# A change to a kernel

A Trainium2 kernel in raw Bass. Each change is traced through the code before it is run; then its result is given, and at the end why.

## The inputs

The reference program's inputs, by name, type and shape:

~~~text
x: float32 [3125, 96]
src: int32 [103125]
dst: int32 [103125]
edge_attr_32: float32 [103125, 32]
L0_gnn_W: float32 [3, 96, 96]
L0_gnn_att_src: float32 [3, 4, 24]
L0_gnn_att_dst: float32 [3, 4, 24]
L0_gnn_bias: float32 [3, 96]
L1_gnn_W1: float32 [96, 96]
L1_gnn_b1: float32 [96]
L1_gnn_W2: float32 [96, 96]
L1_gnn_b2: float32 [96]
L1_gnn_gamma: float32 [96]
L1_gnn_beta: float32 [96]
L1_gnn_eps: float32 [1]
L2_gnn_qW: float32 [96, 96]
L2_gnn_kW: float32 [96, 96]
L2_gnn_vW: float32 [96, 96]
L3_gnn_We: float32 [32, 96]
L3_gnn_be: float32 [96]
L3_gnn_W1: float32 [96, 96]
L3_gnn_b1: float32 [96]
L3_gnn_W2: float32 [96, 96]
L3_gnn_b2: float32 [96]
L3_gnn_gamma: float32 [96]
L3_gnn_beta: float32 [96]
~~~

## The kernel

This version passes the check below. Parts that the changes do not touch are left out, as marked.

~~~python
import math
import concourse.bass as bass
from concourse import mybir
from contextlib import ExitStack, nullcontext
N, D, E, ED, HEADS, LAYERS = 3125, 96, 103125, 32, 4, 3
DH = D // HEADS
P = 128
NT = -(-N // P)
NP = NT * P
NFULL = N // P
NREST = N - NFULL * P
ET = -(-E // P)
EREST = E - (P - 1) * ET
G = 13
NG = ET // G
BT = 5
NB = NT // BT
BW = BT * P
HW = BW // 2
VW = 32
VC = DH + 1
# ... lines 22 to 27 left out
SORTED_TILES = -(-(ET + NT) // TB) * TB
# ... lines 29 to 31 left out
T_CHUNKS = -(-ET // P)
# ... lines 33 to 35 left out
ZF = 5000
# ... lines 37 to 42 left out
AX = mybir.AxisListType
def bcast_rows(ap, n):
    return ap.unsqueeze(0).to_broadcast([n, ap.shape[0]])
class Chain:
    def __init__(self, eng, sem, base=0):
        self.eng, self.sem, self.base, self.n = eng, sem, base, 0
# ... lines 49 to 52 left out
def wait(eng, sem, value):
    if not isinstance(value, int) or value > 0:
        eng.wait_ge(sem, value)
# ... lines 56 to 63 left out
def program(nc, a, out):
    ctx = ExitStack()
    with ctx:
        sb = lambda n, s, d=f32: ctx.enter_context(nc.sbuf_tensor(n, s, d))
        counts = [nc.dram_tensor(f"counts{w}", [NP * NP + P, 1], u16) for w in range(2)]
        log_counts = nc.dram_tensor("log_counts", [NP, NP], f32)
        xtab = nc.dram_tensor("xtab", [NP, D], f32)
        halves_rows = [c[0:NP * NP, :].rearrange("(r c) o -> r (c o)", c=NP) for c in counts]
        edges = {"slot": nc.dram_tensor("edge_slot", [P, ET], i32), "ends": nc.dram_tensor("edge_ends", [P, ET, 2], f32),
                 "base": nc.dram_tensor("slot_base", [T_CHUNKS * P, NT], f32), "column": nc.dram_tensor("tile_column", [T_CHUNKS * P, 1], i32),
                 "sorted": nc.dram_tensor("sorted_edges", [SORTED_GROUPS * GROUP_ROWS, RW], f32)}
        x = sb("x", [P, NT, D])
        ident = sb("ident", [P, P])
        y = sb("y", [P, NT, D])
        with ExitStack() as c2:
            sb2 = lambda n, s, d=f32: c2.enter_context(nc.sbuf_tensor(n, s, d))
            hx = sb2("hx", [P, NT, HEADS, VW])
            att = sb2("att", [P, NT, 2 * HEADS])
            src_row = sb2("src_row", [P, HEADS, NP])
            wext = sb2("wext", [D, D + 2 * HEADS])
            arow = sb2("arow", [D, 2, D])
            def project(layer, cur):
                with ExitStack() as c3:
                    xT = c3.enter_context(nc.sbuf_tensor(f"xT{layer}", [D, NP], f32))
                    gat_project(nc, a, layer, cur, ident, xT, hx, wext, arow, att)
                    source_rows(nc, f"sr{layer}", xT, wext, src_row)
            def project_first(xT, block, entry):
                projected = gat_project(nc, a, 0, x, ident, xT, hx, wext, arow, att, block, entry)
                rows_kept = source_rows(nc, "sr0", xT, wext, src_row, block, projected)
                def psum_free(eng):
                    for sem, value in (projected, rows_kept):
                        eng.wait_ge(sem, value)
                return psum_free
            begin(nc, a, x, ident, wext, arow, counts, edges, project_first)
            make_tables(nc, ident, halves_rows, log_counts)
            for layer in range(LAYERS):
                if layer:
                    project(layer, y)
                gat_attend(nc, a, layer, ident, hx, att, src_row, log_counts, y, edges)
        layer_norm(nc, "n0", x, y)
        xT = sb("xT", [D, NP])
        transpose_and_project(nc, "t1", x, ident, xT)
        gin_pool(nc, a, x, xT, halves_rows)
        mlp_norm(nc, a, "L1_gnn", ident, xT, y)
        layer_norm(nc, "n1", x, y)
        with ExitStack() as c2:
            hx = c2.enter_context(nc.sbuf_tensor("hx2", [P, NT, HEADS, VW], f32))
            dot_attend(nc, a, x, ident, xT, hx, log_counts, y)
        layer_norm(nc, "n2", x, y)
        edge_messages(nc, a, x, y, xtab, ident, edges)
        transpose_and_project(nc, "gs", y, ident, xT)
        mlp_norm(nc, a, "L3_gnn", ident, xT, y)
        layer_norm(nc, "n3", x, y)
        store(nc, x, out)
def load_gat_weights(sp, a, layer, wext, arow, loaded):
    sp.dma_start(wext[:, 0:D], a["L0_gnn_W"][layer]).then_inc(loaded, 16)
    for k, name in enumerate(("L0_gnn_att_src", "L0_gnn_att_dst")):
        sp.dma_start(arow[:, k, :], bcast_rows(a[name][layer].rearrange("h c -> (h c)"), D)).then_inc(loaded, 16)
def begin(nc, a, x, ident, wext, arow, counts, edges, project):
    ctx = ExitStack()
    with ctx:
        ctx.enter_context(nc.cleanup_on_exit())
        sb = lambda n, s, d=f32: ctx.enter_context(nc.sbuf_tensor("pl" + n, s, d))
        sem = lambda n: nc.alloc_semaphore("st" + n)
        zeros = sb("zeros", [P, ZF], u16)
        unused_row = sb("unused_row", [P, TB, RW])
        src_i, dst_i, block_i, local_i, part_i = (sb(n, [P, ET], i32) for n in ("src_i", "dst_i", "block_i", "local_i", "part_i"))
        cell, block_f, slot_f = (sb(n, [P, ET]) for n in ("cell", "block_f", "slot_f"))
        ends = sb("ends", [P, ET, 2])
        earlier, before, ones = (sb(n, [P, P], bf16) for n in ("earlier", "before", "ones"))
        xT = sb("xT", [D, NP])
        cell_slot = sb("cell_slot", [P, 2, G], i32)
        cell_add = sb("cell_add", [P, 2, G], u16)
        nlow, first, moved = (sb(n, [P, G]) for n in ("nlow", "first", "moved"))
        spare_i, spare = sb("spare_i", [P, 1], i32), sb("spare", [P, 1])
        same = sb("same", [P, G, P], bf16)
        member = sb("member", [P, ET, NT], bf16)
        block_id = sb("block_id", [P, NT])
        tile_id = sb("tile_id", [P, T_CHUNKS])
        block_step = sb("block_step", [P, NT - 1])
        hist = sb("hist", [P, T_CHUNKS, NT], bf16)
        tiles_f, tiles_i = sb("tiles_f", [P, NT]), sb("tiles_i", [P, NT], i32)
        PAD = 16
        scan = sb("scan", [P, 2, PAD + NT])
        first_tile = sb("first_tile", [P, NT])
        base = sb("base", [P, T_CHUNKS, NT])
        past = sb("past", [P, T_CHUNKS, NT - 1])
        column_f, column_i = sb("column_f", [P, T_CHUNKS]), sb("column_i", [P, T_CHUNKS], i32)
        base_row = sb("base_row", [P, 2, RANK_T, NT])
# ... lines 153 to 159 stand in the diff
            sem(n) for n in ("members_made", "counted", "hist_kept", "summed", "base_made", "base_stored", "rank_ready", "rank_used", "slots_made", "stored"))
        row_loaded = [sem(f"row_loaded{k}") for k in range(2)]
        pieces = [(t, min(RANK_T, ET - t)) for t in range(0, ET, RANK_T)]
# ... lines 163 to 168 stand in the diff
                load_gat_weights(sp, a, 0, wext, arow, loaded)
                sp.wait_ge(x_padded, 1)
                sp.dma_start(x[:, 0:NFULL, :], a["x"][0:NFULL * P, :].rearrange("(t p) d -> p t d", p=P)).then_inc(loaded, 16)
                sp.dma_start(x[0:NREST, NFULL, :], a["x"][NFULL * P:N, :]).then_inc(loaded, 16)
                sp.wait_ge(padded, 2)
                for ap, t in ((a["src"], src_i), (a["dst"], dst_i)):
                    for lo, hi in ((0, 112), (112, P - 1)):
# ... lines 176 to 186 stand in the diff
                    sp.dma_start(sorted_groups[g], unused_row[:].rearrange("p k w -> p (k w)")).then_inc(rows_cleared, 16)
                sp.wait_ge(base_made, 1)
                sp.dma_start(edges["base"][:, :].rearrange("(c p) b -> p c b", p=P), base[:]).then_inc(base_stored, 16)
                sp.wait_ge(base_stored, 16)
                for n, (t, m) in enumerate(pieces):
                    if n >= 2:
                        sp.wait_ge(rank_used, n - 1)
                    sp.dma_start(base_row[:, n % 2, 0:m, :].rearrange("p t b -> p (t b)"),
                                 bcast_rows(edges["base"][t:t + m, :].rearrange("t b -> (t b)"), P)).then_inc(row_loaded[n % 2], 16)
                sp.wait_ge(base_made, 2)
                sp.dma_start(edges["column"][:, :].rearrange("(p c) o -> p (c o)", p=P), column_i[:]).then_inc(stored, 16)
                sp.wait_ge(slots_made, 1)
                sp.dma_start(edges["ends"][:, :, :], ends[:]).then_inc(stored, 16)
                sp.dma_start(edges["slot"][:, :], block_i[:]).then_inc(stored, 16)
                sp.wait_ge(stored, 48)
                sp.wait_ge(rows_cleared, 16 * SORTED_GROUPS)
            @block.gpsimd
            def _(pool):
                nc.gpsimd.memset(ident[:], 0.0).then_inc(const_made, 1)
                nc.gpsimd.memset(before[:], 1.0).then_inc(const_made, 1)
                nc.gpsimd.memset(earlier[:], 1.0).then_inc(const_made, 1)
                pool.wait_ge(const_made, 3)
                nc.gpsimd.affine_select(out=ident[:], in_=ident[:], compare_op=ALU.not_equal, fill=1.0, base=0, pattern=[[-1, P]], channel_multiplier=1)
                nc.gpsimd.affine_select(out=before[:], in_=before[:], compare_op=ALU.is_gt, fill=0.0, base=0, pattern=[[1, P]], channel_multiplier=-1)
                nc.gpsimd.affine_select(out=earlier[:], in_=earlier[:], compare_op=ALU.is_gt, fill=0.0, base=0, pattern=[[-1, P]], channel_multiplier=1)
                nc.gpsimd.iota(spare_i[:, 0:1], pattern=[[0, 1]], base=NP * NP, channel_multiplier=1)
                nc.gpsimd.iota(block_id[:], pattern=[[1, NT]], base=0, channel_multiplier=0, allow_small_or_imprecise_dtypes=True)
                nc.gpsimd.iota(tile_id[:], pattern=[[1, T_CHUNKS]], base=0, channel_multiplier=T_CHUNKS, allow_small_or_imprecise_dtypes=True)
                nc.gpsimd.memset(ones[:], 1.0).then_inc(consts_ready, 1)
            @block.vector
            def _(dve):
                nc.vector.memset(x[:, NFULL, :], 0.0).then_inc(x_padded, 1)
                for t in (src_i, dst_i):
                    nc.vector.memset(t[96:P, :], NP - 1).then_inc(padded, 1)
                nc.vector.memset(zeros[:], 0.0).then_inc(zeros_set, 1)
                nc.vector.memset(hist[:], 0.0)
                nc.vector.memset(scan[:], 0.0)
                nc.vector.memset(block_step[:], float(D))
                nc.vector.memset(unused_row[:], 0.0).then_inc(row_cleared, 1)
                dve.wait_ge(row_cleared, 1)
                nc.vector.memset(unused_row[:, :, ED:ED + 1], -1.0).then_inc(row_made, 1)
            def entry(eng):
                eng.wait_ge(consts_ready, 1)
                eng.wait_ge(loaded, 16 * LOADS)
# ... lines 231 to 251 stand in the diff
                def count(g):
                    if g:
                        pe.wait_ge(rows_free, g)
                    else:
                        pe.wait_ge(cells_made, 1)
                    for j in range(G):
                        last = nc.tensor.transpose(rows[:, j * P:(j + 1) * P], cell[:, g * G + j:g * G + j + 1].to_broadcast([P, P]), ident[:])
                    last.then_inc(rows_ready, 1)
                def histogram():
                    pe.wait_ge(members_made, 1)
                    for c in range(T_CHUNKS):
                        m = min(P, ET - c * P)
                        for b in range(NT):
                            last = nc.tensor.matmul(psH[0:m, c * NT + b:c * NT + b + 1], member[:, c * P:c * P + m, b], ones[:, 0:1], start=True, stop=True)
                    last.then_inc(counted, 1)
                def prefix():
                    pe.wait_ge(hist_kept, 1)
                    for c in range(T_CHUNKS):
                        nc.tensor.matmul(psB[:, c * NT:(c + 1) * NT], before[:], hist[:, c, :], start=True, stop=(c == 0))
                        for e in range(c):
                            nc.tensor.matmul(psB[:, c * NT:(c + 1) * NT], ones[:], hist[:, e, :], start=False, stop=(e == c - 1))
                    for c in range(T_CHUNKS):
                        last = nc.tensor.matmul(psB[:, T_CHUNKS * NT:(T_CHUNKS + 1) * NT], ones[:], hist[:, c, :], start=(c == 0), stop=(c == T_CHUNKS - 1))
                    last.then_inc(summed, 1)
                def ranks(n):
                    t, m = pieces[n]
                    if n:
                        pe.wait_ge(rank_used, n)
                    for f in range(0, m, HALF_T):
                        k = min(HALF_T, m - f)
                        last = nc.tensor.matmul(psR[:, f // HALF_T, 0:k * NT], before[:], member[:, t + f:t + f + k, :].rearrange("p t b -> p (t b)"),
                                                start=True, stop=True)
                    last.then_inc(rank_ready, 1)
                for g in range(NG):
                    count(g)
                    if g == HIST_AT:
                        histogram()
                    if g == HIST_AT + 2:
                        prefix()
                    if RANKS_AT <= g < RANKS_AT + len(pieces):
                        ranks(g - RANKS_AT)
            @block.vector
            def _(dve):
# ... lines 295 to 300 stand in the diff
                nc.vector.scalar_tensor_tensor(cell[:], cell[:], float(NP), slot_f[:], ALU.mult, ALU.add).then_inc(cells_made, 1)
                dve.wait_ge(cells_made, 1)
                def count(g):
                    half = g % 2
                    key = cell[:, g * G:(g + 1) * G]
                    dve.wait_ge(rows_ready, g + 1)
                    nc.vector.tensor_tensor(same[:], rows[:, 0:G * P].rearrange("p (t c) -> p t c", c=P),
                                            key.unsqueeze(2).to_broadcast([P, G, P]), ALU.is_equal).then_inc(rows_free, 1)
# ... lines 309 to 319 stand in the diff
                    step(nc.vector.tensor_tensor(moved[:], moved[:], first[:], ALU.mult))
                    step(nc.vector.tensor_scalar(cell_slot[:, half, :], moved[:], spare[:, 0:1], None, ALU.add))
                    dve.sem_inc(slots_ready, 1)
                def members():
                    nc.vector.tensor_scalar(block_i[:], dst_i[:], 7, None, ALU.logical_shift_right)
                    nc.vector.tensor_copy(ends[:, :, 1], src_i[:])
                    step(nc.vector.tensor_scalar(local_i[:], dst_i[:], P - 1, None, ALU.bitwise_and))
                    nc.vector.tensor_copy(block_f[:], block_i[:])
# ... lines 328 to 334 stand in the diff
                    dve.wait_ge(counted, 1)
                    part = ET - (T_CHUNKS - 1) * P
                    nc.vector.tensor_copy(hist[:, 0:T_CHUNKS - 1, :], psH[:, 0:(T_CHUNKS - 1) * NT].rearrange("p (c b) -> p c b", b=NT))
                    nc.vector.tensor_copy(hist[0:part, T_CHUNKS - 1, :], psH[0:part, (T_CHUNKS - 1) * NT:T_CHUNKS * NT]).then_inc(hist_kept, 1)
                def bases():
                    dve.wait_ge(summed, 1)
                    step(nc.vector.tensor_scalar(tiles_i[:], psB[:, T_CHUNKS * NT:(T_CHUNKS + 1) * NT], float(P - 1), None, ALU.add))
                    step(nc.vector.tensor_scalar(tiles_i[:], tiles_i[:], 7, None, ALU.logical_shift_right))
                    nc.vector.tensor_copy(tiles_f[:], tiles_i[:])
                    step(nc.vector.tensor_copy(scan[:, 0, PAD:PAD + NT], tiles_i[:]))
                    for n in range(5):
                        step(nc.vector.tensor_tensor(scan[:, (n + 1) % 2, PAD:PAD + NT], scan[:, n % 2, PAD:PAD + NT],
                                                     scan[:, n % 2, PAD - (1 << n):PAD - (1 << n) + NT], ALU.add))
                    tile_end = scan[:, 1, PAD:PAD + NT]
                    step(nc.vector.tensor_tensor(first_tile[:], tile_end, tiles_f[:], ALU.subtract))
                    nc.vector.scalar_tensor_tensor(base[:], first_tile[:].unsqueeze(1).to_broadcast([P, T_CHUNKS, NT]), float(P),
                                                   psB[:, 0:T_CHUNKS * NT].rearrange("p (c b) -> p c b", b=NT), ALU.mult, ALU.add).then_inc(base_made, 1)
                    step(nc.vector.tensor_tensor(past[:], tile_id[:].unsqueeze(2).to_broadcast([P, T_CHUNKS, NT - 1]),
                                                 tile_end[:, 0:NT - 1].unsqueeze(1).to_broadcast([P, T_CHUNKS, NT - 1]), ALU.is_ge))
                    step(nc.vector.tensor_tensor(past[:], past[:], block_step[:].unsqueeze(1).to_broadcast([P, T_CHUNKS, NT - 1]), ALU.mult))
                    step(nc.vector.reduce_sum(column_f[:], past[:], axis=AX.X))
                    nc.vector.tensor_copy(column_i[:], column_f[:]).then_inc(base_made, 1)
                def place(n):
                    t, m = pieces[n]
                    dve.wait_ge(row_loaded[n % 2], 16 * (n // 2 + 1))
                    dve.wait_ge(rank_ready, n + 1)
                    for f in range(0, m, HALF_T):
                        k = min(HALF_T, m - f)
                        last = nc.vector.tensor_tensor(ranked[:, f:f + k, :].rearrange("p t b -> p (t b)"), psR[:, f // HALF_T, 0:k * NT],
                                                       base_row[:, n % 2, f:f + k, :].rearrange("p t b -> p (t b)"), ALU.add)
                    last.then_inc(rank_used, 1)
                    dve.wait_ge(rank_used, n + 1)
                    step(nc.vector.tensor_tensor(ranked[:, 0:m, :], ranked[:, 0:m, :], member[:, t:t + m, :], ALU.mult))
                    step(nc.vector.reduce_sum(slot_f[:, t:t + m], ranked[:, 0:m, :], axis=AX.X))
                for g in range(NG):
                    count(g)
                    if g == HIST_AT - 1:
                        members()
                    if g == HIST_AT + 1:
                        keep_histogram()
                    if g == HIST_AT + 3:
                        bases()
                    if RANKS_AT <= g < RANKS_AT + len(pieces):
                        place(g - RANKS_AT)
                    if g == RANKS_AT + len(pieces):
                        step(nc.vector.tensor_copy(local_i[:], slot_f[:]))
                        step(nc.vector.tensor_scalar(block_i[:], local_i[:], 11, 11, ALU.logical_shift_right, ALU.logical_shift_left))
                        step(nc.vector.tensor_scalar(part_i[:], local_i[:], P - 1, 4, ALU.bitwise_and, ALU.logical_shift_left))
                        step(nc.vector.tensor_tensor(block_i[:], block_i[:], part_i[:], ALU.add))
                        step(nc.vector.tensor_scalar(part_i[:], local_i[:], 7, TB - 1, ALU.logical_shift_right, ALU.bitwise_and))
                        nc.vector.tensor_tensor(block_i[:], block_i[:], part_i[:], ALU.add).then_inc(slots_made, 1)
def transpose_and_project(nc, tag, cur, ident, xT, project=None, outer=None, entry=None):
    ctx = ExitStack()
    with ctx:
        if outer is None:
            ctx.enter_context(nc.cleanup_on_exit())
        sb = lambda n, s, d=f32: ctx.enter_context(nc.sbuf_tensor(tag + n, s, d))
        sem = lambda n: nc.alloc_semaphore(tag + n)
        groups = [(t, min(4, NT - t)) for t in range(0, NT, 4)]
        psT = ctx.enter_context(nc.psum_tensor(tag + "psT", [D, 2, 512], f32))
        psH = ctx.enter_context(nc.psum_tensor(tag + "psH", [P, 2, 512], f32))
        turned, evacuated, projected, kept = (sem(n) for n in ("turned", "evacuated", "projected", "kept"))
        with (nullcontext(outer) if outer else nc.Block()) as block:
            more = project(ctx, block, sem, sb) if project else None
            @block.tensor
            def _(pe):
                if entry:
                    entry(pe)
                for n, (t, k) in enumerate(groups):
                    if n >= 2:
                        pe.wait_ge(evacuated, n - 1)
                    for j in range(k):
                        last = nc.tensor.transpose(psT[:, n % 2, j * P:(j + 1) * P], cur[:, t + j, :], ident[:])
                    last.then_inc(turned, 1)
                if more:
                    weights, width, ready, keep = more
                    ready(pe)
                    pe.wait_ge(evacuated, len(groups))
                    for n, (t, k) in enumerate(groups):
                        if n >= 2:
                            pe.wait_ge(kept, n - 1)
                        for j in range(k):
                            last = nc.tensor.matmul(psH[:, n % 2, j * width:(j + 1) * width], xT[:, (t + j) * P:(t + j + 1) * P],
# ... lines 418 to 424 left out
            if more:
                @block.vector
                def _(dve):
# ... lines 428 to 431 left out
                    for n, (t, k) in enumerate(groups):
                        dve.wait_ge(projected, n + 1)
                        keep.group(psH[:, n % 2, 0:k * width].rearrange("p (t w) -> p t w", w=width), t, k).then_inc(kept, 1)
# ... lines 435 to 438 left out
def gat_project(nc, a, layer, cur, ident, xT, hx, wext, arow, att, outer=None, entry=None):
    WE = D + 2 * HEADS
    def project(ctx, block, sem, sb):
# ... lines 442 to 447 left out
        def start(dve):
# ... lines 449 to 451 left out
            for k in range(2):
                step(nc.vector.tensor_tensor(prod[:, k, :], wext[:, 0:D], arow[:, k, :], ALU.mult))
                nc.vector.reduce_sum(wext[:, D + k * HEADS:D + (k + 1) * HEADS], prod[:, k, :].rearrange("p (h c) -> p h c", c=DH),
                                     axis=AX.X).then_inc(weights_made, 1)
# ... lines 456 to 463 left out
def make_tables(nc, ident, halves_rows, log_counts):
    ctx = ExitStack()
    with ctx:
        ctx.enter_context(nc.cleanup_on_exit())
        sb = lambda n, s, d=f32: ctx.enter_context(nc.sbuf_tensor("mt" + n, s, d))
        sem = lambda n: nc.alloc_semaphore("mt" + n)
# ... lines 470 to 475 left out
        ps = ctx.enter_context(nc.psum_tensor("mtps", [P, 3, 1024], f32))
# ... lines 477 to 480 left out
        with nc.Block() as block:
            @block.sync
            def _(sp):
# ... lines 484 to 487 left out
                for n, (j, k) in enumerate(pieces):
                    if n >= RING:
                        sp.wait_ge(summed, n - RING + 1)
                    for w, part in enumerate(halves_rows):
                        sp.dma_start(half[:, n % RING, w], part[k * BW:(k + 1) * BW, j * BW:(j + 1) * BW].rearrange("(t p) c -> p t c", p=P)).then_inc(loaded[n % RING], 16)
# ... lines 493 to 521 left out
            def _(dve):
                nc.vector.memset(tiny[:], TINY).then_inc(tiny_made, 1)
                def add_parts(n):
# ... lines 525 to 527 left out
                    nc.vector.tensor_tensor(cnt[:, n % OUTS], half[:, n % RING, 0], half[:, n % RING, 1], ALU.add).then_inc(summed, 1)
                add_parts(0)
                for n in range(len(pieces)):
# ... lines 531 to 533 left out
                    nc.vector.scalar_tensor_tensor(logs[:, n % OUTS], logs[:, n % OUTS], FAR, logs[:, n % OUTS], ALU.mult, ALU.min).then_inc(logs_made, 1)
def source_rows(nc, tag, xT, wext, src_row, outer=None, projected=None):
    ctx = ExitStack()
    with ctx:
        if outer is None:
            ctx.enter_context(nc.cleanup_on_exit())
        sem = lambda n: nc.alloc_semaphore(tag + n)
        ps = ctx.enter_context(nc.psum_tensor(tag + "ps", [P, 4, 512], f32))
        row_ready, row_kept = sem("row_ready"), sem("row_kept")
        chunks = [(h, c, min(512, NP - c)) for h in range(HEADS) for c in range(0, NP, 512)]
        with (nullcontext(outer) if outer else nc.Block()) as block:
            @block.tensor
            def _(pe):
                if projected:
                    pe.wait_ge(*projected)
                for n, (h, c, m) in enumerate(chunks):
                    if n >= 4:
                        pe.wait_ge(row_kept, n - 3)
                    nc.tensor.matmul(ps[:, n % 4, 0:m], wext[:, D + h:D + h + 1].to_broadcast([D, P]), xT[:, c:c + m], start=True, stop=True).then_inc(row_ready, 1)
# ... lines 553 to 558 left out
def edge_scatter(nc, ctx, a, edges, tag, first, last):
    sb = lambda n, s, d=f32: ctx.enter_context(nc.sbuf_tensor(tag + n, s, d))
    sem = lambda n: nc.alloc_semaphore(tag + n)
    STAGES = 3
    count = last - first
    slot = sb("slot", [P, count * G], i32)
    ends = sb("ends", [P, count * G, 2])
    feat = sb("feat", [P, STAGES, G, ED])
    stage = sb("stage", [P, STAGES, G, RW])
# ... lines 568 to 570 left out
    def run(pool):
        pool.dma_start(slot[:], edges["slot"][:, first * G:last * G]).then_inc(tables_loaded, 16)
        pool.dma_start(ends[:], edges["ends"][:, first * G:last * G, :]).then_inc(tables_loaded, 16)
# ... lines 574 to 576 left out
        most = flat[0:(P - 1) * ET * ED].rearrange("(p f) -> p f", f=ET * ED)
        rest = flat[(P - 1) * ET * ED:E * ED].rearrange("(p f) -> p f", p=1)
        loads = lambda i: 32 if (first + i) * G < EREST else 16
        def load(i):
# ... lines 581 to 584 left out
            pool.dma_start(rows[0:P - 1, :], most[:, g * G * ED:(g + 1) * G * ED]).then_inc(feat_loaded[k], 16)
            n = min(G, EREST - g * G)
            if n > 0:
                pool.dma_start(rows[P - 1:P, 0:n * ED], rest[:, g * G * ED:(g * G + n) * ED]).then_inc(feat_loaded[k], 16)
# ... lines 589 to 591 left out
        for i in range(count):
# ... lines 593 to 595 left out
            pool.wait_ge(feat_loaded[k], sum(loads(m) for m in range(k, i + 1, STAGES)))
            if i >= STAGES:
                pool.wait_ge(scattered[k], 16 * G * (i // STAGES))
            nc.gpsimd.tensor_copy(stage[:, k, :, 0:ED], feat[:, k, :, :]).then_inc(staged, 1)
            nc.gpsimd.tensor_copy(stage[:, k, :, ED:RW], ends[:, i * G:(i + 1) * G, :]).then_inc(staged, 1)
            pool.wait_ge(staged, 2 * i + 2)
            for t in range(i * G, (i + 1) * G):
                nc.gpsimd.indirect_dma_start(edges["sorted"][:, :], bass.IndirectOffsetOnAxis(ap=slot[:, t:t + 1], axis=0),
                                             stage[:, k, t - i * G, :], None).then_inc(scattered[k], 16)
        for k in range(STAGES):
            pool.wait_ge(scattered[k], 16 * G * len(range(k, count, STAGES)))
    return run
def gat_attend(nc, a, layer, ident, hx, att, src_row, log_counts, y, edges):
    ctx = ExitStack()
    tag = f"ga{layer}"
    with ctx:
        ctx.enter_context(nc.cleanup_on_exit())
        sb = lambda n, s, d=f32: ctx.enter_context(nc.sbuf_tensor(tag + n, s, d))
        sem = lambda n: nc.alloc_semaphore(tag + n)
# ... lines 615 to 620 left out
        HALF = NP // 2
# ... lines 622 to 657 left out
        psE = ctx.enter_context(nc.psum_tensor(tag + "psE", [P, 2, 1024], f32))
        psO = ctx.enter_context(nc.psum_tensor(tag + "psO", [P, 2, 2, 512], f32))
# ... lines 660 to 690 left out
        with nc.Block() as block:
            @block.sync
            def _(sp):
                sp.dma_start(bias[:], bcast_rows(a["L0_gnn_bias"][layer], P)).then_inc(bias_loaded, 16)
                for _, _, load in loads:
                    if load[0] == "near":
                        _, j, q, f, free = load
                        wait(sp, max_done, free)
# ... lines 699 to 710 left out
            def _(dve):
                nc.vector.tensor_scalar(src_fifth[:], att[:, :, 0:HEADS], SLOPE, None, ALU.mult)
                nc.vector.tensor_scalar(least[:], att[:, :, HEADS:2 * HEADS], -(1.0 - SLOPE), None, ALU.mult)
                nc.vector.tensor_scalar(dst_less[:], att[:, :, HEADS:2 * HEADS], -1.0 / (1.0 - SLOPE), None, ALU.add).then_inc(setup, 1)
                dve.wait_ge(setup, 1)
                def maximum(j, n):
# ... lines 717 to 722 left out
                    nc.vector.tensor_tensor_reduce(out=unused[:], in0=near[:, f, :], in1=src_row[:, h, f * HALF:(f + 1) * HALF], scale=1.0, scalar=LOWEST,
                                                   op0=ALU.add, op1=ALU.max, accum_out=top[:, q, h, f:f + 1]).then_inc(max_done, 1)
                def columns(j):
# ... lines 726 to 729 left out
                    step(nc.vector.scalar_tensor_tensor(col[:, 0], col[:, 0], 1.0 / (1.0 - SLOPE), dst_less[:, tiles, :], ALU.mult, ALU.add))
                    step(nc.vector.scalar_tensor_tensor(col[:, 1], col[:, 0], SLOPE, col[:, 0], ALU.mult, ALU.max))
                    step(nc.vector.tensor_tensor(dst_bias[:, j % 2], att[:, tiles, HEADS:2 * HEADS], col[:, 1], ALU.subtract))
                def add_bias(r, q):
# ... lines 734 to 739 left out
                    nc.vector.tensor_scalar(logit[:, r % 2, q, 0:width], mask[:, k, 0:width], dst_bias[:, j % 2, q, h:h + 1], None, ALU.add).then_inc(dve_biased, 1)
                def finish_logit(r, q):
# ... lines 742 to 747 left out
                    part = logit[:, r % 2, q, 0:width]
                    nc.vector.scalar_tensor_tensor(part, src_row[:, h, first:first + width], least[:, j * BT + q, h:h + 1], part, ALU.max, ALU.add).then_inc(logit_ready, 1)
                def output(j):
# ... lines 751 to 753 left out
                    for e in range(2):
                        for k in range(2):
                            part = psO[:, k, :, :].rearrange("p f c -> p (f c)")[:, 0:BW].rearrange("p (q h e c) -> p q h e c", h=2, e=2, c=VW)[:, :, :, e, 0:VC]
                            total = o_sum[:, :, 2 * k:2 * k + 2, :]
                            last = nc.vector.tensor_tensor(total, total, part, ALU.add) if e else nc.vector.tensor_copy(total, part)
                        step(last)
                    step(nc.vector.tensor_scalar(rden[:], o_sum[:, :, :, DH], 1e-16, None, ALU.add))
                    step(nc.vector.reciprocal(rden[:], rden[:]))
                    step(nc.vector.tensor_tensor(yb.rearrange("p q (h c) -> p q h c", h=HEADS), o_sum[:, :, :, 0:DH], rden[:].unsqueeze(3).to_broadcast([P, BT, HEADS, DH]), ALU.mult))
                    step(nc.vector.tensor_tensor(yb, yb, bias[:].unsqueeze(1).to_broadcast([P, BT, D]), ALU.add))
# ... lines 764 to 856 left out
def layer_norm(nc, tag, x, y):
    ctx = ExitStack()
    with ctx:
        ctx.enter_context(nc.cleanup_on_exit())
        sb = lambda n, s, d=f32: ctx.enter_context(nc.sbuf_tensor(tag + n, s, d))
        sem = lambda n: nc.alloc_semaphore(tag + n)
        mean, var = sb("mean", [P, NT]), sb("var", [P, NT])
        steps, var_ready, std_ready = (sem(n) for n in ("steps", "var_ready", "std_ready"))
        with nc.Block() as block:
            @block.vector
            def _(dve):
                step = Chain(dve, steps)
                over = lambda t: t[:].unsqueeze(2).to_broadcast([P, NT, D])
                step(nc.vector.tensor_tensor(x[:], x[:], y[:], ALU.add))
                step(nc.vector.reduce_sum(mean[:], x[:], axis=AX.X))
                step(nc.vector.tensor_scalar(mean[:], mean[:], 1.0 / D, None, ALU.mult))
                step(nc.vector.tensor_tensor(x[:], x[:], over(mean), ALU.subtract))
                step(nc.vector.tensor_tensor(y[:], x[:], x[:], ALU.mult))
                step(nc.vector.reduce_sum(var[:], y[:], axis=AX.X))
                nc.vector.tensor_scalar(var[:], var[:], 1.0 / D, LN_EPS, ALU.mult, ALU.add).then_inc(var_ready, 1)
                dve.wait_ge(std_ready, 1)
                step(nc.vector.reciprocal(var[:], var[:]))
                step(nc.vector.tensor_tensor(x[:], x[:], over(var), ALU.mult))
# ... lines 880 to 883 left out
def gin_pool(nc, a, x, xT, halves_rows):
    ctx = ExitStack()
    with ctx:
        ctx.enter_context(nc.cleanup_on_exit())
        sb = lambda n, s, d=f32: ctx.enter_context(nc.sbuf_tensor("gin" + n, s, d))
        sem = lambda n: nc.alloc_semaphore("gin" + n)
# ... lines 890 to 893 left out
        ps = ctx.enter_context(nc.psum_tensor("ginps", [D, 2, 2, 512], f32))
# ... lines 895 to 897 left out
        with nc.Block() as block:
            @block.sync
            def _(sp):
                sp.dma_start(eps[:], bcast_rows(a["L1_gnn_eps"], D)).then_inc(eps_loaded, 16)
                for n, (j, k) in enumerate(pieces):
                    if n >= RING:
                        sp.wait_ge(summed, n - RING + 1)
                    for w, part in enumerate(halves_rows):
                        sp.dma_start(half[:, n % RING, w], part[k * BW:(k + 1) * BW, j * BW:(j + 1) * BW].rearrange("(t p) c -> p t c", p=P)).then_inc(loaded[n % RING], 16)
# ... lines 907 to 918 left out
            def _(dve):
                def add_parts(n):
# ... lines 921 to 923 left out
                    nc.vector.tensor_tensor(cnt[:, n % RING], half[:, n % RING, 0], half[:, n % RING, 1], ALU.add).then_inc(summed, 1)
                def keep(j):
                    dve.wait_ge(used, NB * (j + 1))
                    block_T = xT[:, j * BW:(j + 1) * BW].rearrange("p (f c) -> p f c", f=2)
                    nc.vector.scalar_tensor_tensor(block_T, block_T, eps[:, 0:1], ps[:, j % 2, :, 0:HW], ALU.mult, ALU.add).then_inc(kept, 1)
                dve.wait_ge(eps_loaded, 16)
                nc.vector.tensor_scalar(eps[:], eps[:], 1.0, None, ALU.add).then_inc(eps_made, 1)
# ... lines 931 to 936 left out
def mlp_norm(nc, a, layer, ident, xT, y):
    ctx = ExitStack()
    with ctx:
        ctx.enter_context(nc.cleanup_on_exit())
        sb = lambda n, s, d=f32: ctx.enter_context(nc.sbuf_tensor(layer + n, s, d))
        sem = lambda n: nc.alloc_semaphore(layer + n)
        w = sb("w", [D, 2, D])
        vec = sb("vec", [D, 4])
        z1, z2 = sb("z1", [D, NP]), sb("z2", [D, NP])
        stat = sb("stat", [D, 4])
        ps = [ctx.enter_context(nc.psum_tensor(f"{layer}ps{k}", [D, 2, 512], f32)) for k in range(2)]
        psY = ctx.enter_context(nc.psum_tensor(layer + "psY", [P, 2, 512], f32))
# ... lines 949 to 952 left out
        chunks = [(c, min(512, NP - c)) for c in range(0, NP, 512)]
        groups = [(t, min(4, NT - t)) for t in range(0, NT, 4)]
        with nc.Block() as block:
            @block.sync
            def _(sp):
                for k in range(2):
                    sp.dma_start(w[:, k, :], a[f"{layer}_W{k + 1}"]).then_inc(loaded, 16)
                for k, name in enumerate(("b1", "b2", "gamma", "beta")):
                    sp.dma_start(vec[:, k:k + 1], a[f"{layer}_{name}"].unsqueeze(1)).then_inc(loaded, 16)
# ... lines 962 to 990 left out
            def _(dve):
                step = Chain(dve, steps)
                dve.wait_ge(acted[1], len(chunks))
                step(nc.vector.reduce_sum(stat[:, 0:1], z2[:, 0:N], axis=AX.X))
                step(nc.vector.tensor_scalar(stat[:, 0:1], stat[:, 0:1], 1.0 / N, None, ALU.mult))
                step(nc.vector.tensor_scalar(z2[:], z2[:], stat[:, 0:1], None, ALU.subtract))
                step(nc.vector.tensor_tensor(z1[:, 0:N], z2[:, 0:N], z2[:, 0:N], ALU.mult))
                step(nc.vector.reduce_sum(stat[:, 1:2], z1[:, 0:N], axis=AX.X))
                nc.vector.tensor_scalar(stat[:, 1:2], stat[:, 1:2], 1.0 / N, BN_EPS, ALU.mult, ALU.add).then_inc(var_ready, 1)
                dve.wait_ge(std_ready, 1)
                step(nc.vector.reciprocal(stat[:, 2:3], stat[:, 2:3]))
                nc.vector.tensor_tensor(stat[:, 3:4], stat[:, 2:3], vec[:, 2:3], ALU.mult).then_inc(scaled, 1)
# ... lines 1003 to 1022 left out
def project_heads(nc, a, xT, heads_T):
    ctx = ExitStack()
    with ctx:
        ctx.enter_context(nc.cleanup_on_exit())
        sb = lambda n, s, d=f32: ctx.enter_context(nc.sbuf_tensor("ph" + n, s, d))
        sem = lambda n: nc.alloc_semaphore("ph" + n)
        weights = sb("weights", [D, 2, HEADS, VW])
        ps = ctx.enter_context(nc.psum_tensor("phps", [P, 4, 512], f32))
        w_cleared, w_loaded, projected, kept_k, kept_q = (sem(n) for n in ("w_cleared", "w_loaded", "projected", "kept_k", "kept_q"))
        jobs = [(w, c, min(512, NP - c)) for c in range(0, NP, 512) for w in range(2)]
# ... lines 1033 to 1058 left out
def dot_attend(nc, a, x, ident, xT, hx, log_counts, y):
    value_project(nc, a, x, ident, xT, hx)
    ctx = ExitStack()
    with ctx:
        sb = lambda n, s, d=f32: ctx.enter_context(nc.sbuf_tensor("dot" + n, s, d))
        heads_T = {w: sb(w + "_T", [P, NP]) for w in "kq"}
        project_heads(nc, a, xT, heads_T)
        ctx.enter_context(nc.cleanup_on_exit())
        sem = lambda n: nc.alloc_semaphore("dot" + n)
# ... lines 1068 to 1077 left out
        psS = ctx.enter_context(nc.psum_tensor("dotpsS", [P, S_BUFS, 2, 512], f32))
        psO = ctx.enter_context(nc.psum_tensor("dotpsO", [P, 2, 512], f32))
# ... lines 1080 to 1104 left out
        with nc.Block() as block:
# ... lines 1106 to 1175 left out
            def _(dve):
                def output(j):
# ... lines 1178 to 1181 left out
                    step(nc.vector.tensor_scalar(rden[:], o[:, :, :, DH], 1e-8, None, ALU.add))
                    step(nc.vector.reciprocal(rden[:], rden[:]))
                    for h in range(HEADS):
                        last = nc.vector.tensor_tensor(yb[:, :, h * DH:(h + 1) * DH], o[:, :, h, 0:DH],
                                                       rden[:, :, h:h + 1].to_broadcast([P, BT, DH]), ALU.mult)
                    step(last)
                    step(nc.vector.tensor_tensor(yb, yb, x[:, j * BT:(j + 1) * BT, :], ALU.add))
                nc.vector.memset(less_one[:], -1.0).then_inc(one_made, 1)
                for t in range(TILES):
                    dve.wait_ge(cnt_made, t + 1)
                    for f in range(2):
                        part = 2 * t + f
                        cols = slice(f * HW, (f + 1) * HW)
                        dve.wait_ge(exp_ready, 2 * part + 2)
                        w = work[:, t % W_BUFS, :, cols]
                        nc.vector.tensor_scalar(w, w, EXP_LOW, EXP_HIGH, ALU.max, ALU.min).then_inc(clipped, 1)
                        dve.wait_ge(clipped, part + 1)
                        nc.vector.tensor_tensor(w, w, cnt[:, t % C_BUFS, cols].unsqueeze(1).to_broadcast([P, HEADS, HW]), ALU.mult).then_inc(prob_ready, 1)
# ... lines 1200 to 1202 left out
def edge_messages(nc, a, x, y, xtab, ident, edges):
    ctx = ExitStack()
    with ctx:
        ctx.enter_context(nc.cleanup_on_exit())
        sb = lambda n, s, d=f32: ctx.enter_context(nc.sbuf_tensor("em" + n, s, d))
        sem = lambda n: nc.alloc_semaphore("em" + n)
        ROWS = 3
        CT = 4
# ... lines 1211 to 1225 left out
        same = sb("same", [P, 2, CT, P])
        ps_f = ctx.enter_context(nc.psum_tensor("emps_f", [P, 512], f32))
        ps_m = ctx.enter_context(nc.psum_tensor("emps_m", [P, 2, 512], f32))
        ps_a = ctx.enter_context(nc.psum_tensor("emps_a", [P, BANKS, 512], f32))
# ... lines 1230 to 1237 left out
        with nc.Block() as block:
# ... lines 1239 to 1252 left out
            def _(pool):
                nc.gpsimd.iota(local_id[:], pattern=[[1, P]], base=0, channel_multiplier=0, allow_small_or_imprecise_dtypes=True).then_inc(id_made, 1)
                pool.wait_ge(x_stored, 16)
                for g in range(SORTED_GROUPS):
                    h = g % 2
                    pool.wait_ge(src_ready, g + 1)
                    for c in range(NCH):
                        if g >= 2:
                            pool.wait_ge(raw_ready, (g - 2) * NCH + c + 1)
                        for t in range(c * CT, (c + 1) * CT):
                            nc.gpsimd.indirect_dma_start(xg[:, h, t, :], None, xtab[:, :],
                                                         bass.IndirectOffsetOnAxis(ap=src[:, h, t:t + 1], axis=0)).then_inc(gathered[h][c], 16)
# ... lines 1265 to 1287 left out
            def _(dve):
# ... lines 1289 to 1291 left out
                nc.vector.tensor_tensor(xe[:], x[:], be[:].unsqueeze(1).to_broadcast([P, NT, D]), ALU.add).then_inc(xe_made, 1)
# ... lines 1293 to 1301 left out
                for v in range(CHUNKS):
# ... lines 1303 to 1306 left out
                    nc.vector.tensor_tensor(same[:, v % 2, :, :], local_id[:].unsqueeze(1).to_broadcast([P, CT, P]),
                                            row[:, g % ROWS, lo:lo + CT, ED:ED + 1].to_broadcast([P, CT, P]), ALU.is_equal).then_inc(same_ready, 1)
                    dve.wait_ge(pre_ready, v + 1)
                    dve.wait_ge(gathered[g % 2][c], 16 * CT * (g // 2 + 1))
                    nc.vector.tensor_tensor(msg[:, v % 2, :, :].rearrange("p t d -> p (t d)"), ps_m[:, v % 2, 0:CT * D],
                                            xg[:, g % 2, lo:lo + CT, :].rearrange("p t d -> p (t d)"), ALU.add).then_inc(raw_ready, 1)
# ... lines 1313 to 1315 left out
                for k in range(BANKS):
                    lo = k * BANK_BLOCKS
                    nc.vector.tensor_tensor(y[:, lo:lo + BANK_BLOCKS, :].rearrange("p t d -> p (t d)"), ps_a[:, k, 0:BANK_BLOCKS * D],
                                            x[:, lo:lo + BANK_BLOCKS, :].rearrange("p t d -> p (t d)"), ALU.add)
            @block.tensor
            def _(pe):
# ... lines 1322 to 1327 left out
                for v in range(CHUNKS + 1):
# ... lines 1329 to 1340 left out
                    if v:
# ... lines 1342 to 1344 left out
                        for t in range(CT):
                            pe.reg_load(at, column[0:1, w * CT + t:w * CT + t + 1])
                            lo = pe.snap(at, min_val=0, max_val=(BANKS - 1) * 512 + (BANK_BLOCKS - 1) * D)
                            last = nc.tensor.matmul(flat_a[:, bass.ds(lo, D)], same[:, w % 2, t, :], msg[:, w % 2, t, :],
# ... lines 1349 to 1376 left out
~~~

## The check

Each version is built for the chip and then run in the instruction-level simulator with its race detector on. The run must end, and the outputs must be finite and agree with the reference within bounds. A version can fail by a data race, a semaphore race, a deadlock, NaN or inf, wrong values, a read of memory that it has not written, or a refusal by the build. The simulator fills memory that was never written with NaN and refuses most reads of bytes that still belong to an earlier tile.

## Change 1, to the kernel above

~~~diff
--- before.py
+++ after.py
@@ -153,7 +153,7 @@
         ranked = sb("ranked", [P, RANK_T, NT])
         zeros_set, padded, x_padded, loaded, const_made, consts_ready, steps, row_cleared, row_made, rows_cleared = (
             sem(n) for n in ("zeros_set", "padded", "x_padded", "loaded", "const_made", "consts_ready", "steps", "row_cleared", "row_made", "rows_cleared"))
-        zeroed = sem("zeroed")
+        zeroed = [sem(f"zeroed{w}") for w in range(2)]
         cells_made, slots_ready, rows_ready, rows_free = (sem(n) for n in ("cells_made", "slots_ready", "rows_ready", "rows_free"))
         added = [sem(f"added{w}") for w in range(2)]
         members_made, counted, hist_kept, summed, base_made, base_stored, rank_ready, rank_used, slots_made, stored = (
@@ -163,6 +163,8 @@
         HALF_T = RANK_T // 2
         LOADS = 11
         ZEROS = NP * NP // (P * ZF)
+        table_of = lambda t: t % 2 if t >= G else 0
+        adds_before = lambda t, w: sum(table_of(e) == w for e in range(t))
         with nc.Block() as block:
             @block.sync
             def _(sp):
@@ -176,11 +178,11 @@
                         sp.dma_start(t[lo:hi, :], ap[lo * ET:hi * ET].rearrange("(p t) -> p t", t=ET)).then_inc(loaded, 16)
                     sp.dma_start(t[P - 1:P, 0:EREST], ap[(P - 1) * ET:E].rearrange("(p t) -> p t", p=1)).then_inc(loaded, 16)
                 sp.wait_ge(zeros_set, 1)
-                for part in counts:
+                for part, cleared in zip(counts, zeroed):
                     v = part[0:NP * NP, :].rearrange("(p j f) o -> j p (f o)", p=P, f=ZF)
                     for j in range(ZEROS):
-                        sp.dma_start(v[j], zeros[:]).then_inc(zeroed, 16)
-                    sp.dma_start(part[NP * NP:NP * NP + P, :], zeros[:, 0:1]).then_inc(zeroed, 16)
+                        sp.dma_start(v[j], zeros[:]).then_inc(cleared, 16)
+                    sp.dma_start(part[NP * NP:NP * NP + P, :], zeros[:, 0:1]).then_inc(cleared, 16)
                 sp.wait_ge(row_made, 1)
                 sorted_groups = edges["sorted"][:, :].rearrange("(g p k) w -> g p (k w)", p=P, k=TB)
                 for g in range(SORTED_GROUPS):
@@ -231,21 +233,25 @@
             psum_free = project(xT, block, entry)
             rows = ctx.enter_context(nc.psum_tensor("plrows", [P, 4 * 512], f32))
             psR = ctx.enter_context(nc.psum_tensor("plpsR", [P, 2, 512], f32))
-            psH = ctx.enter_context(nc.psum_tensor("plpsH", [P, 512], f32))
-            psB = ctx.enter_context(nc.psum_tensor("plpsB", [P, 512], f32))
+            psH = ctx.enter_context(nc.psum_tensor("plpsH", [P, 256], f32))
+            psB = ctx.enter_context(nc.psum_tensor("plpsB", [P, 256], f32))
+            psC = ctx.enter_context(nc.psum_tensor("plpsC", [P, 512], f32))
+            earlier_p, block_id_p = psC[:, 0:P], psC[:, P:P + NT]
             @block.gpsimd
             def _(pool):
-                pool.wait_ge(zeroed, 16 * len(counts) * (ZEROS + 1))
+                pool.wait_ge(zeroed[0], 16 * (ZEROS + 1))
                 for t in range(ET):
                     g, j = divmod(t, G)
+                    w = table_of(t)
                     if j == 0:
                         pool.wait_ge(slots_ready, g + 1)
-                    if t >= 2:
-                        pool.wait_ge(added[t % 2], 16 * (t // 2))
-                    nc.gpsimd.indirect_dma_start(counts[t % 2][:, :], bass.IndirectOffsetOnAxis(ap=cell_slot[:, g % 2, j:j + 1], axis=0),
-                                                 cell_add[:, g % 2, j:j + 1], None, compute_op=ALU.add).then_inc(added[t % 2], 16)
+                    if t == G:
+                        pool.wait_ge(zeroed[1], 16 * (ZEROS + 1))
+                    wait(pool, added[w], 16 * adds_before(t, w))
+                    nc.gpsimd.indirect_dma_start(counts[w][:, :], bass.IndirectOffsetOnAxis(ap=cell_slot[:, g % 2, j:j + 1], axis=0),
+                                                 cell_add[:, g % 2, j:j + 1], None, compute_op=ALU.add).then_inc(added[w], 16)
                 for w in range(2):
-                    pool.wait_ge(added[w], 16 * (ET // 2))
+                    pool.wait_ge(added[w], 16 * adds_before(ET, w))
             @block.tensor
             def _(pe):
                 psum_free(pe)
@@ -295,6 +301,9 @@
                 dve.wait_ge(consts_ready, 1)
                 dve.wait_ge(loaded, 16 * LOADS)
                 step = Chain(dve, steps)
+                psum_free(dve)
+                step(nc.vector.tensor_copy(earlier_p, earlier[:]))
+                step(nc.vector.tensor_copy(block_id_p, block_id[:]))
                 nc.vector.tensor_copy(spare[:], spare_i[:])
                 step(nc.vector.tensor_copy(slot_f[:], dst_i[:]))
                 step(nc.vector.tensor_copy(cell[:], src_i[:]))
@@ -309,11 +318,11 @@
                     dve.wait_ge(rows_free, g + 1)
                     if g >= 2:
                         done = (g - 1) * G
-                        dve.wait_ge(added[0], 16 * -(-done // 2))
-                        dve.wait_ge(added[1], 16 * (done // 2))
+                        for w in range(2):
+                            wait(dve, added[w], 16 * adds_before(done, w))
                     step(nc.vector.reduce_sum(nlow[:], same[:], axis=AX.X))
                     step(nc.vector.tensor_copy(cell_add[:, half, :], nlow[:]))
-                    step(nc.vector.tensor_tensor(same[:], same[:], earlier[:].unsqueeze(1).to_broadcast([P, G, P]), ALU.mult))
+                    step(nc.vector.tensor_tensor(same[:], same[:], earlier_p.unsqueeze(1).to_broadcast([P, G, P]), ALU.mult))
                     step(nc.vector.reduce_sum(nlow[:], same[:], axis=AX.X))
                     step(nc.vector.tensor_scalar(first[:], nlow[:], 0.0, None, ALU.is_equal))
                     step(nc.vector.tensor_scalar(moved[:], key, spare[:, 0:1], None, ALU.subtract))
@@ -328,7 +337,7 @@
                     for b in range(BANK_BLOCKS - 1, NT - 1, BANK_BLOCKS):
                         nc.vector.memset(block_step[:, b:b + 1], float(512 - (BANK_BLOCKS - 1) * D))
                     step(nc.vector.tensor_copy(ends[:, :, 0], local_i[:]))
-                    nc.vector.tensor_tensor(member[:], block_f[:].unsqueeze(2).to_broadcast([P, ET, NT]), block_id[:].unsqueeze(1).to_broadcast([P, ET, NT]),
+                    nc.vector.tensor_tensor(member[:], block_f[:].unsqueeze(2).to_broadcast([P, ET, NT]), block_id_p.unsqueeze(1).to_broadcast([P, ET, NT]),
                                             ALU.is_equal).then_inc(members_made, 1)
                     dve.wait_ge(members_made, 1)
                 def keep_histogram():
~~~

### Trace

1. Hunks in order.
 - `zeroed` becomes two semaphores.
 - New lambdas `table_of` and `adds_before`.
 - SP zeroes each count table on its own semaphore.
 - `psH` and `psB` shrink from 512 to 256 fp32. New `psC` [P, 512] has views `earlier_p` (128 columns) and `block_id_p` (25 columns).
 - Pool add loop: the table comes from `table_of(t)`, with waits through `wait(...)` and the wait for table 1's zeros at `t == G`.
 - DVE prologue: `psum_free(dve)` and two copies into `psC`.
 - DVE `count`: new reuse waits, and the `earlier` operand is read from PSUM.
 - DVE `members`: the `block_id` operand is read from PSUM.

2. Zeroing. NP = 3200, so NP*NP = 10,240,000 and `ZEROS` = 10,240,000 / 640,000 = 16. Each table gets 16 bulk DMAs and one for the spare rows: 17 × 16 = 272. Pool waits `zeroed[0]` for `16 * (ZEROS + 1)` = 272, the full sum of that semaphore. The Trainium skill's DMA page says only the full count shows that all data has landed, because engines of several DMAs fill a shared semaphore independently. Waiting for the full total satisfies that. `zeroed[1]` also reaches 272. Both lists are zipped in table order, so `zeroed[w]` belongs to `counts[w]`.

3. Is any add to table 1 issued before its zeros? `table_of(t)` is 0 for t = 0..12. At t = 13, `table_of` gives 13 % 2 = 1, and this is the first table 1 add. `if t == G: pool.wait_ge(zeroed[1], ...)` stands before it on the same queue. No add to table 1 precedes that line.

4. Add loop by hand.
 - t = 0: w = 0, `adds_before` = 0; `wait` skips zero values.
 - t = 1: waits `added[0]` ≥ 16. t = 12: waits ≥ 192.
 - t = 13: w = 1, nothing before in that table, no wait.
 - t = 14: w = 0, 13 before, waits 208.
 - t = 15: w = 1, one before, waits 16.
 - t = 400: w = 0; 13 plus the evens 14..398 (193) gives 206, so 3296.
 - t = 805: w = 1; the odds 13..803 are 396, so 6336.
 Each accumulate therefore waits for every earlier one into its table. That answers the page's warning that an accumulating DMA can lose another write landing between its read and its write. At most one DMA is in flight per semaphore, so a threshold cannot be met by a different DMA's partial increments.

5. End totals. Table 0: 13 plus the evens 14..804 (396) = 409. Table 1: the odds 13..805 = 397. The sum is 806 = ET. The last Pool waits ask 6544 and 6352, exactly what is incremented. Every tile is added once, and both consumers of the counts shown add the two halves, so a different split leaves the sum unchanged.

6. Reuse of `cell_slot` and `cell_add`. At g = 2 DVE writes half 0, last used by tiles 0..12. `done` = 13, the waits are `added[0]` ≥ 208 and none for table 1. All thirteen first-group adds went to table 0, so 208 covers them. At g = 3, `done` = 26: table 0 is 13 + 6 = 19 (304), table 1 is 7 (112), covering tiles 13..25. At g = 61, `done` = 780: table 0 is 13 + the evens 14..778 (383) = 396, table 1 is the odds 13..779 = 384; the sum is 780. Could this wait on something later than itself? It needs groups up to g-2, whose slots DVE already announced. No cycle arises. The SP zeroing is issued before SP's wait on `base_made`, so Pool's first waits do not depend on later DVE work either.

7. PSUM space. Per partition: rows 4 × 512 × 4 = 8192, psR 4096, psH 1024, psB 1024, psC 2048; total 16384 bytes, exactly the 16 KiB. By bytes it fits. Does `nc.psum_tensor` round a 1 KiB tensor up to a bank? Then nine banks would be needed and the build would refuse. The printed code has no other smaller-than-bank PSUM tensor to test this, and bank padding is described for the pool allocator layer. This stays a residual risk. In declaration order, rows take banks 0–3, psR 4–5, psH and psB the halves of bank 6, psC bank 7.

8. Widths. T_CHUNKS = ceil(806/128) = 7; `psH` uses 7 × 25 = 175 columns, `psB` uses 8 × 25 = 200. Both are under 256. `psC` uses 153 of 512. No output crosses a bank.

9. Does sharing bank 6 break anything? PE fills psH in `histogram`, increments `counted`; DVE waits it, copies out, and the second copy increments `hist_kept`. PE's `prefix` starts with `pe.wait_ge(hist_kept, 1)` and only then writes psB. DVE reads psB after `summed`. PE and DVE thus never touch bank 6 at once: the first copy precedes the second on a FIFO queue, and `prefix` already needs both results. As for `first_mm` clearing bits over the whole bank: every psH matmul is start and stop, with its value already evacuated. Within psB, each chunk's accumulation finishes before the next start, so cleared bits do not hurt any open group.

10. DVE writes to psC against earlier owners of PSUM. The projection's PSUM tensors were released, and their banks are reused by `rows`. `psum_free(dve)` waits on `projected` and `rows_kept`, the same pair PE waits before reusing that space. Their values are in left-out lines. The transposes' evacuation precedes the projection through `pe.wait_ge(evacuated, len(groups))`. Can DVE block itself? Its share of the projection was traced into the same block earlier, by `project(xT, block, entry)`, so it is ahead on the queue. PE's projection work likewise precedes PE's counting. No later DVE instruction is needed for those increments, as far as printed.

11. Sources and ordering of the copies. `earlier` and `block_id` are written by Pool in an earlier section of the same Block before `consts_ready`, and DVE waits for it. Each copy is wrapped in `step`, the chain used for dependent steps throughout. The views are written in full (128 and 25 columns, 128 partitions) before `count(0)` or `members` reads them. Neither view is written again.

12. Legality. DVE writes psC as fp32, a 4-byte dtype, as the PSUM page requires. `same * earlier_p` has one PSUM input and one SBUF input; `member` compares SBUF `block_f` with PSUM `block_id_p`. A VectorE instruction may take one PSUM tensor input, so both hold. Values 0, 1 and 0..24 are exact in fp32; the results remain 0 or 1, so bf16 outputs lose nothing.

13. Collisions on bank 7 during the loop: PE writes rows, psH, psB and psR only, all elsewhere under the layout of step 7, and no printed ScalarE line touches psC. DVE's `count` reads psC while PE may write psR or psH in other banks.

14. Names: `wait` is the module helper; `w` in `count` is a function-local loop variable; the lambdas are defined before the Block that uses them. The uses of `zeroed` in the diff all take an element or `zip` the list.

15. Weighing. No certain fault is found. The riskiest new access is the DVE write into `psC`, which stands behind `psum_free(dve)`; the main residual is whether two half-bank tensors pack into one bank, with refusal if not. The forecast is a pass.

Verdict before the run: it passes the check (chance of passing: 81 in 100).

### Result

The version was refused by the build.

~~~text
AssertionError: ran out of PSUM while allocating tensor plpsC (dt.float32[128, 512])
  line 1383, in kernel: program(nc, args, out)
  line 97, in program: begin(nc, a, x, ident, wext, arow, counts, edges, project_first)
  line 238, in begin: psC = ctx.enter_context(nc.psum_tensor("plpsC", [P, 512], f32))
~~~

## Why change 1 failed

Another version passed the same check. Against the failing version:

~~~diff
--- before.py
+++ after.py
@@ -233,8 +233,8 @@
             psum_free = project(xT, block, entry)
             rows = ctx.enter_context(nc.psum_tensor("plrows", [P, 4 * 512], f32))
             psR = ctx.enter_context(nc.psum_tensor("plpsR", [P, 2, 512], f32))
-            psH = ctx.enter_context(nc.psum_tensor("plpsH", [P, 256], f32))
-            psB = ctx.enter_context(nc.psum_tensor("plpsB", [P, 256], f32))
+            psHB = ctx.enter_context(nc.psum_tensor("plpsHB", [P, 2, 256], f32))
+            psH, psB = psHB[:, 0, :], psHB[:, 1, :]
             psC = ctx.enter_context(nc.psum_tensor("plpsC", [P, 512], f32))
             earlier_p, block_id_p = psC[:, 0:P], psC[:, P:P + NT]
             @block.gpsimd
~~~

The message reports the shortage of PSUM; the rule behind it is read from the version that passed. `psH` and `psB`, each `[P, 256]` fp32, did not pack into one bank. The PSUM page gives 8 banks of 2 KiB per partition. `plrows` is 4 × 512 × 4 = 8192 bytes, four banks; `plpsR` is 4096 bytes, two.

If `psH` and `psB` take a bank each, all eight are gone when `psC = ctx.enter_context(nc.psum_tensor("plpsC", [P, 512], f32))` asks for a ninth. The message names exactly that tensor. By bytes the sum is 8192 + 4096 + 1024 + 1024 + 2048 = 16384, the whole 16 KiB, so bytes alone would not refuse it. Packed halves would leave `plpsC` starting exactly at bank 7, so straddling does not explain it either.

The repair declares `psHB` as `[P, 2, 256]`, 2048 bytes, and cuts both views from it. The byte total is unchanged and it builds, which points to the cost per tensor. Whether the builder pads the size or aligns the start is not shown; either gives the same count. The repair cures the shortage. The kernel before the change had no `psC` and used 4 + 2 + 1 + 1 = 8 banks.

On a chip. The build refuses this version, so no program exists and nothing reaches a chip.

The trace in hindsight. Step 7 went wrong in the weighing. It asked whether a 1 KiB tensor is rounded up to a bank and drew the consequence, "nine banks would be needed and the build would refuse", which is what happened. It then laid out "psH and psB the halves of bank 6", and steps 9 and 13 argued from that layout, though no printed line supports packing.

The printed code leaned the other way. Every printed `psum_tensor` has a free size that is a multiple of 512 fp32, even where fewer columns are used: the original `psH` held 175 and `psB` 200, each declared 512 wide. A total with no spare byte also leaves nothing for any rounding. Step 15 kept the risk as a residual and still forecast a pass.

The counts in steps 2 to 6 hold on recount (409 + 397 = 806). Step 9's ordering of `counted`, `hist_kept` and `summed` applies to the repaired version, where the two views do share a bank.

To carry over. When a change narrows PSUM tensors of raw Bass below 2 KiB per partition to make room for another, count a whole bank for each tensor, not bytes. The version that passed shows the safe form: two halves cut as views of one tensor of 2 KiB.
